# A change to a kernel

A Trainium2 kernel in raw Bass. Each change is traced through the code before it is run; then its result is given, and at the end why.

## The inputs

From the reference program:

~~~python
kernel_name = 'mk_flamingo_gated_d4_seqx_r8_b2e90d'
~~~

The reference program's inputs, by name, type and shape:

~~~text
x: float32 [8, 128, 128]
ctx_1024: float32 [8, 77, 128]
g_xattn: float32 [4]
g_ffn: float32 [4]
L0_xattn_W: float32 [128, 128]
L0_xattn_b: float32 [128]
L0_ffn_clip_x: float32 [1]
L0_ffn_clip_down: float32 [1]
L0_ffn_w_gate: float32 [352, 128]
L0_ffn_w_up: float32 [352, 128]
L0_ffn_w_down: float32 [128, 352]
L1_xattn_Wq: float32 [128, 128]
L1_xattn_bq: float32 [128]
L1_xattn_Wk: float32 [128, 128]
L1_xattn_bk: float32 [128]
L1_xattn_Wv: float32 [128, 128]
L1_xattn_bv: float32 [128]
L1_xattn_Wo: float32 [128, 128]
L1_xattn_bo: float32 [128]
L1_ffn_w_gate: float32 [512, 128]
L1_ffn_w_up: float32 [512, 128]
L1_ffn_w_down: float32 [128, 512]
L2_xattn_w_sim: float32 [384]
L2_xattn_b_sim: float32 [1]
L2_xattn_W_qv: float32 [512, 128]
L2_xattn_b_qv: float32 [128]
L2_ffn_w_gate: float32 [352, 128]
L2_ffn_w_up: float32 [352, 128]
L2_ffn_w_down: float32 [128, 352]
L3_xattn_w_q: float32 [128, 128]
L3_xattn_w_k: float32 [128, 128]
L3_xattn_w_v: float32 [128, 128]
L3_xattn_w_o: float32 [128, 128]
L3_ffn_W_in: float32 [128, 512]
L3_ffn_b_in: float32 [512]
L3_ffn_W_out: float32 [512, 128]
L3_ffn_b_out: float32 [128]
~~~

## The kernel

This version passes the check below. Parts that the changes do not touch are left out, as marked.

~~~python
from contextlib import ExitStack
import concourse.bass as bass
from concourse import mybir
F32 = mybir.dt.float32
BF16 = mybir.dt.bfloat16
ALU = mybir.AluOpType
ACT = mybir.ActivationFunctionType
AX = mybir.AxisListType
P = 128
B = 8
HB = B // 2
HT = HB * P
# ... lines 13 to 15 left out
I1 = 512
ROUND = 12582912.0
ROUND_HALVES = 6291456.0
EPS = 1e-5
QUAD = 32
GROUPS = ((0, 2), (2, 6), (6, 10))
# ... lines 22 to 27 stand in the diff
        self.e = P // heads
        self.per_quad = QUAD // self.e
        self.ub = unit_batches
        self.units = B // unit_batches
        self.cols = self.per_quad * S
        self.width = heads * S
# ... lines 34 to 41 left out
    def piece_of_scores(self, sb4, i):
        if self.ub == 2:
            half = sb4[:, :, i * self.cols:(i + 1) * self.cols]
        else:
            half = sb4[:, 2 * i:2 * i + 2, 0:self.cols]
        return half.rearrange("p j (h s) -> p j h s", s=S)
H1 = Heads(8, 2)
H3 = Heads(16, 1)
UPDATES = [2, 2, H1.units, B, 2, 2, H3.units, 3]
# ... lines 51 to 53 left out
def z_count(l, g):
    return HB * (2 * sum(k not in PLAIN for k in range(l)) + g + 1)
# ... lines 56 to 59 left out
N_PLACE1, N_PLACE3 = placements(H1), placements(H3)
def flamingo_stack(nc, x, ctx_in, g_xattn, g_ffn,
# ... lines 62 to 65 left out
    with ExitStack() as ctx:
        def sb(name, shape, dt=F32):
            return ctx.enter_context(nc.sbuf_tensor(name, shape, dt))
        def bank(name, shape=(P, 512), dt=F32):
            return ctx.enter_context(nc.psum_tensor(name, list(shape), dt))
        X = sb("X", [P, B, P])
        Z = sb("Z", [P, B, P])
        ZT = sb("ZT", [P, B, P])
        ZQ = sb("ZQ", [P, B, P])
        ZCT = sb("ZCT", [P, B, P], BF16)
        TMP = sb("TMP", [P, B, P])
        stats = sb("stats", [P, B, 6])
        meanvar = sb("meanvar", [P, B, 2])
        veps = sb("veps", [P, B])
        rstd = sb("rstd", [P, B])
        minus_half = sb("minus_half", [P, B])
# ... lines 82 to 84 left out
        ident = sb("ident", [P, P])
# ... lines 86 to 96 left out
        sig = sb("sig", [P, 2])
# ... lines 98 to 100 left out
        HC = sb("HC", [P, 4096], BF16)
        ZC = HC[:, 0:B * P].rearrange("p (b d) -> p b d", b=B)
# ... lines 103 to 119 left out
        WF0c = HC[:, 1024:1792].rearrange("p (c d) -> p c d", c=6)
# ... lines 121 to 125 left out
        WD0c = HC[:, 1792:2176]
        WD0T = sb("WD0T", [P, 3, P], BF16)
        wd0s = sb("wd0s", [P, 1])
        wd0i = sb("wd0i", [P, 1])
        wd0a = sb("wd0a", [P, 1])
        wf0a = sb("wf0a", [P, 6])
        diag = sb("diag", [P, P])
# ... lines 133 to 139 stand in the diff
        gs0 = sb("gs0", [P, 6])
        hm = sb("hm", [P, 8])
        hm1 = sb("hm1", [P, B])
        WQ1 = sb("WQ1", [P, P])
        WK1 = sb("WK1", [P, P])
# ... lines 145 to 153 left out
        hmask1 = sb("hmask1", [P, H1.per_quad])
        hmask3 = sb("hmask3", [P, H3.per_quad])
        KT1 = A2[:, 0 * B * S:1 * B * S].rearrange("p (b s) -> p b s", b=B)
        KB1 = sb("KB1", [P, B, H1.per_quad, S])
        KT3 = A2[:, 1 * B * S:2 * B * S].rearrange("p (b s) -> p b s", b=B)
        KB3 = sb("KB3", [P, B, H3.per_quad, S])
        V1 = sb("V1", [S, B, H1.n, H1.e + 1])
        V3 = sb("V3", [S, B, H3.n, H3.e + 1])
        VC1 = sb("VC1", [P, B, H1.ch, 3 * (H1.e + 1)])
        VC3 = sb("VC3", [P, B, H3.ch, 3 * (H3.e + 1)])
        QT = TMP
# ... lines 165 to 167 left out
        rcu = sb("rcu", [P, 2 * H1.n])
# ... lines 169 to 200 left out
        be = sb("be", [B, 2, P])
# ... lines 202 to 218 left out
        F4T = HC[:, :].bitcast(F32)[:, 0:2 * W4]
        WF2Q = WF2[:, :, :].rearrange("p k s -> p (k s)")
        H2T = A2[:, :].rearrange("p (b c d) -> p b c d", b=B, c=3)
        H2P = [WF1[:, :, :].rearrange("p (b c) d -> p b (c d)", b=HB),
               SG[:, 0:HB * 384].rearrange("p (b d) -> p b d", b=HB)]
# ... lines 224 to 229 stand in the diff
        bin3 = sb("bin3", [P, 4])
        WOUT = sb("WOUT", [P, 4, P])
        WOUTd = sb("WOUTd", [P, 4, P])
        wouta = sb("wouta", [P, 4])
        wouts = sb("wouts", [P, 4])
# ... lines 235 to 238 left out
        SBK = [SB4[:, i, :] for i in range(4)]
        TB = [bank(f"TB{i}") for i in range(2)]
        OB = [bank(f"OB{i}") for i in range(2)]
# ... lines 242 to 244 left out
        def signal(name):
            return ctx.enter_context(nc.semaphore(name))
# ... lines 247 to 295 left out
        s_g_pm = signal("g_pm")
        s_g_rows = signal("g_rows")
        s_gates_act = signal("gates_act")
        s_gelu = signal("gelu")
        s_gu = signal("gu")
# ... lines 301 to 328 left out
        s_ln_aggr = signal("ln_aggr")
# ... lines 330 to 338 left out
        s_rstd = signal("rstd")
# ... lines 340 to 374 left out
        s_wint = signal("wint")
# ... lines 376 to 384 left out
        s_x_ready = signal("x_ready")
        s_x_biased = signal("x_biased")
        s_xb = signal("xb")
        s_z_q = signal("z_q")
        s_z_ready = signal("z_ready")
# ... lines 390 to 396 stand in the diff
        s_zt_codes = signal("zt_codes")
        block = ctx.enter_context(nc.Block())
        @block.sync
        def _(eng):
            def load(dst, src, name):
                eng.dma_start(dst, src).then_inc(name, 16)
            def load_x(g):
                load(X[:, g * HB:(g + 1) * HB, :],
# ... lines 405 to 424 left out
            for k, w in enumerate((a3_wq, a3_wk, a3_wv, a3_wo)):
# ... lines 426 to 468 left out
            for n, (b0, b1) in enumerate(LAST):
                eng.wait_ge(s_x_ready, XR[7] + n + 1)
                eng.dma_start(out[b0:b1, :, :].rearrange("b t d -> t b d"),
                              TMP[:, b0:b1, :]).then_inc(s_out_stored, 16)
            eng.wait_ge(s_out_stored, 16 * len(LAST))
        @block.gpsimd
        def _(eng):
            v = nc.gpsimd
            steps = [0]
            def step(ins):
                steps[0] += 1
                ins.then_inc(s_pool_step, 1)
            def settle():
                eng.wait_ge(s_pool_step, steps[0])
# ... lines 483 to 493 left out
            v.tensor_copy(identb[:, :], ident[:, :]).then_inc(s_consts, 1)
            v.tensor_scalar(centre[:, :], ident[:, :], -1.0 / P, None, ALU.add).then_inc(s_centre, 1)
            v.memset(PN[:, :, S:S + 1], 1.0).then_inc(s_pn_ones, 1)
            def rsqrt(l, g):
                b = slice(g * HB, (g + 1) * HB)
                eng.wait_ge(s_ln_aggr, HB * (2 * l + g + 1))
                step(v.tensor_scalar(veps[:, b], meanvar[:, b, 1], EPS, None, ALU.add))
                settle()
                v.tensor_tensor(rstd[:, b], veps[:, b], minus_half[:, b], ALU.pow).then_inc(s_rstd, 1)
            def rsqrt_and_guard(l, g, least, name):
                b = slice(g * HB, (g + 1) * HB)
                eng.wait_ge(s_ln_aggr, HB * (2 * l + g + 1))
                step(v.tensor_scalar(vtiny[:, b], meanvar[:, b, 1], EPS, least * least, ALU.add, ALU.mult))
                settle()
                v.tensor_tensor(dtiny[:, b], vtiny[:, b], plus_half[:, b], ALU.pow).then_inc(name, 1)
                step(v.tensor_scalar(veps[:, b], meanvar[:, b, 1], EPS, None, ALU.add))
                settle()
                v.tensor_tensor(rstd[:, b], veps[:, b], minus_half[:, b], ALU.pow).then_inc(s_rstd, 1)
# ... lines 512 to 518 left out
            v.memset(SP[:, :, :].rearrange("p u (b k) -> p (u b) k", b=2)[:, :, H1.width:H1.pad], 0.0).then_inc(s_pads, 1)
            v.memset(V1[:, :, :, H1.e:H1.e + 1], 1.0).then_inc(s_v_ones, 1)
            v.memset(V3[:, :, :, H3.e:H3.e + 1], 1.0).then_inc(s_v_ones, 1)
# ... lines 522 to 531 left out
            def add_bias(row, gate, normalised):
                step(v.tensor_tensor(row[:, :], row[:, :], tg[:, gate:gate + 1].to_broadcast([P, P]), ALU.mult))
                settle()
                eng.wait_ge(s_z_ready, normalised)
                v.tensor_tensor(X[:, :, :], X[:, :, :], row[:, :].unsqueeze(1).to_broadcast([P, B, P]),
                                ALU.add).then_inc(s_x_biased, 1)
# ... lines 538 to 557 left out
            step(v.tensor_tensor(WIN[:, :, :], WINT[:, :, :], wini[:, :].unsqueeze(2).to_broadcast([P, 4, P]), ALU.mult))
# ... lines 559 to 561 left out
            for op in (ALU.add, ALU.subtract):
# ... lines 563 to 571 left out
            block_keys(H3, KT3, KB3, hmask3, s_kb3, 4)
            rsqrt(4, 0)
            rsqrt(4, 1)
            eng.wait_ge(s_ld_qv, 32)
            add_bias(bqv, 2, z_count(4, 1))
# ... lines 577 to 587 left out
                v.tensor_tensor(dst, r, m, ALU.mult).then_inc(s_f4_done, 1)
            rsqrt_and_guard(5, 1, 1e-12, s_f4_tiny)
            fp4_times_scale(1, ZQ[:, HB:B, :].rearrange("p b (k s) -> p (b k) s", s=16), HB * P // 16)
            for q in range(3):
                if q == 2:
                    eng.wait_ge(s_h_ready, 22)
# ... lines 594 to 604 stand in the diff
        @block.scalar
        def _(eng):
            act = nc.scalar.activation
            def evac(dst, src, name):
                act(dst, src, ACT.Copy).then_inc(name, 1)
            eng.wait_ge(s_consts, 1)
            flat = VC1[:, :, :, :].rearrange("p b c k -> p (b c k)")
            evac(flat, zero[:, 0:1].to_broadcast(list(flat.shape)), s_v_zero)
            def half(t, g):
                return t[:, g * HB:(g + 1) * HB, :]
            def cols(bank_, n=P, count=HB):
                return bank_[:, 0:count * n].rearrange("p (b d) -> p b d", d=n)
            def z_transposed(l, g):
                eng.wait_ge(s_zt_psum, ZTN[l] + g + 1)
                evac(half(ZT, g), cols(TB[g]), s_zt)
            def context(g):
                eng.wait_ge(s_ct_psum, g + 1)
                evac(half(CT, g), TB[g][:, 0:HB * S].rearrange("p (b s) -> p b s", s=S), s_ct)
            def tokens(g):
                eng.wait_ge(s_zt_psum, g + 1)
                evac(half(ZT, g), cols(OB[g]), s_zt)
# ... lines 626 to 630 left out
            def exponentials(g):
                eng.wait_ge(s_s_sub, g + 1)
                eng.wait_ge(s_rstd, g + 1)
                for b in range(g * HB, (g + 1) * HB):
                    act(PR[:, b, :], PR[:, b, :], ACT.Exp, scale=rstd[:, b:b + 1]).then_inc(s_a0_exp, 1)
            def first_values(g):
                eng.wait_ge(s_u0_psum, g + 1)
                evac(U0[0:S, g * HB:(g + 1) * HB, :], OB[g][0:S, :].rearrange("p (b d) -> p b d", d=P), s_u0)
# ... lines 639 to 641 left out
            def rectified(g):
                eng.wait_ge(s_a0_o, g + 1)
                act(half(TMP, g), cols(OB[g]), ACT.Relu).then_inc(s_a0_relu, 1)
# ... lines 645 to 657 left out
            act(clip_e[:, :], clips[:, :], ACT.Exp, scale=-1.0).then_inc(s_gates_act, 1)
# ... lines 659 to 682 left out
            def z_transposed_for_codes(k, banks=TB):
                for g in range(2):
                    eng.wait_ge(s_zc_psum, k + g + 1)
                    evac(half(ZT, g), cols(banks[g]), s_zt_codes)
# ... lines 687 to 694 left out
            for k in range(2):
                act(WF1r[:, 512 * k:512 * (k + 1)], WF1[:, 4 * k:4 * k + 4, :].rearrange("p c d -> p (c d)"),
                    ACT.Copy, scale=wscale[:, k:k + 1], bias=ROUND).then_inc(s_wf1_sum, 1)
# ... lines 698 to 702 left out
            act(bq1s[:, :], bq1[:, :], ACT.Copy, scale=float(H1.e) ** -0.5).then_inc(s_act_step, 1)
            for n in range(6):
# ... lines 705 to 708 left out
                eng.wait_ge(s_gu, n + 1)
                act(SG[0:r, n * HT:(n + 1) * HT], SBK[2 * (n % 2)][0:r, :],
                    ACT.Silu, scale=gs0[0:r, c:c + 1]).then_inc(s_silu, 1)
# ... lines 712 to 718 left out
                if n == 3:
                    act(WF1r[:, 1024:1536], WF1[:, 8:12, :].rearrange("p c d -> p (c d)"),
                        ACT.Copy, scale=wscale[:, 2:3], bias=ROUND).then_inc(s_wf1_sum, 1)
# ... lines 722 to 725 left out
            act(WF1c[:, :, :].rearrange("p c d -> p (c d)"), WF1r[:, 0:1536], ACT.Copy,
                bias=-ROUND).then_inc(s_wf1_code, 1)
            for n in range(6):
# ... lines 729 to 733 left out
                act(HC[0:r, n * HT:(n + 1) * HT], HQ[0:r, n * HT:(n + 1) * HT],
                    ACT.Copy, bias=-ROUND).then_inc(s_h_code, 1)
# ... lines 736 to 746 left out
            def less_mean(l, g, batches=None):
                for b in batches or range(g * HB, (g + 1) * HB):
                    eng.wait_ge(s_ln_aggr, 2 * HB * l + b + 1)
                    act(Z[:, b, :], X[:, b, :], ACT.Identity, scale=-1.0,
                        bias=meanvar[:, b, 0:1]).then_inc(s_z_ready, 1)
            def attention(l, hd, qscale, qbias, obias, units_before, early=None, between=None, behind=None):
# ... lines 753 to 755 left out
                def queries(g):
                    eng.wait_ge(s_qt_psum, 2 * (l // 4) + g + 1)
                    src = cols((TB[0] if l == 2 else SBK[1], OB[1])[g])
                    if qbias is not None:
                        eng.wait_ge(s_act_step, 1)
                        act(half(QT, g), src, ACT.Identity, bias=qbias, scale=qscale).then_inc(s_qt, 1)
                    else:
                        act(half(QT, g), src, ACT.Copy, scale=qscale).then_inc(s_qt, 1)
# ... lines 764 to 769 left out
                for k in range(hd.units + 2):
                    n = units_before + k
                    if k < hd.units:
                        if l == 6:
                            eng.wait_ge(s_rstd, 2 * l + k // HB + 1)
                        for i in range(2):
                            eng.wait_ge(s_a_sub, 2 * n + i + 1)
                            part = SP[:, k % 2, hd.piece_at(i):hd.piece_at(i) + PIECE]
                            if l == 6:
                                act(part, part, ACT.Exp, scale=rstd[:, k:k + 1]).then_inc(s_a_exp, 1)
# ... lines 780 to 805 left out
                    if l == 2 and k == 0:
                        eng.wait_ge(s_wf2_n, 1)
                        act(W2A, W2N, ACT.Abs, scale=4194304.0).then_inc(s_wf2_abs, 1)
# ... lines 809 to 813 left out
            def z_codes_transposed(g):
                eng.wait_ge(s_zc_psum, 2 + g + 1)
                evac(half(ZCT, g), TBb[g][:, 0:HT].rearrange("p (b d) -> p b d", d=P), s_zct)
            def silu1(b):
                eng.wait_ge(s_f1_gs, b // HB + 1)
                eng.wait_ge(s_gu, 6 + b + 1)
                act(SG[:, b * 512:(b + 1) * 512], SBK[2 * (b % 2)][:, :], ACT.Silu,
                    scale=gs1[:, b:b + 1]).then_inc(s_silu, 1)
            def scale1(n):
                eng.wait_ge(s_f1_cs, n + 1)
                for b in ((0, 1), (2, 3), (4, 5), (6,), (7,))[n]:
                    act(HQ[:, b * 512:(b + 1) * 512], H[:, b * 512:(b + 1) * 512], ACT.Copy,
                        scale=cs1[:, b:b + 1], bias=ROUND).then_inc(s_f1_q, 1)
            def codes1(b):
                eng.wait_ge(s_h1t_psum, b + 1)
                act(HC[:, b * 512:(b + 1) * 512], TB[b % 2][:, :], ACT.Copy,
                    bias=-ROUND).then_inc(s_h1_code_late, 1)
# ... lines 831 to 863 left out
            for g in range(2):
                eng.wait_ge(s_pt_psum, 2 + g + 1)
                evac(half(PT, g)[0:S], SBK[2 + g][0:S, :].rearrange("p (b d) -> p b d", d=P), s_pt)
            eng.wait_ge(s_kb3, B)
            for g in range(2):
                eng.wait_ge(s_hq_psum, g + 1)
                evac(half(HQT, g), cols(OB[g]), s_hqt)
            def f4_abs(n, nb):
                at = slice(n % 2 * W4, n % 2 * W4 + nb * 16)
                eng.wait_ge(s_f4_n, n + 1)
                act(F4A[:, at], F4N[:, at], ACT.Abs, scale=4194304.0).then_inc(s_f4_abs, 1)
            def silu2(batches):
                for b in batches:
                    eng.wait_ge(s_gu, 14 + b + 1)
                    act(SG[:, b * I0:(b + 1) * I0], SBK[2 * (b % 2)][:, 0:I0], ACT.Silu).then_inc(s_silu, 1)
            def h2_transposed(batches):
                for b in batches:
                    eng.wait_ge(s_h2t_psum, b + 1)
                    evac(H2T[:, b, :, :], cols(TB[b % 2], count=3), s_h2t)
            less_mean(5, 0)
            eng.wait_ge(s_wf2_psum, 1)
            evac(WF2T[:, 0:4, :], cols(SBK[2]), s_wf2t)
            eng.wait_ge(s_wf2_psum, 2)
            evac(WF2T[:, 4:6, :], cols(SBK[3], count=2), s_wf2t)
            f4_abs(0, HB * P // 16)
            less_mean(5, 1)
            eng.wait_ge(s_wf2_psum, 3)
            eng.wait_ge(s_pads, 1)
            evac(WD2T[:, 0:2, :], cols(OB[0], count=2), s_wf2t)
            evac(WD2T[0:96, 2, :], OB[0][0:96, 2 * P:3 * P], s_wf2t)
# ... lines 894 to 900 stand in the diff
            silu2(range(2, 4))
            f4_abs(2, NB4)
            silu2(range(4, 6))
            f4_abs(3, NB4)
            silu2(range(6, 8))
            f4_abs(4, NB4)
            h2_transposed(range(0, 4))
            f4_abs(5, NB4)
            nc.scalar.preload_act_table(ACT.Exp)
            h2_transposed(range(4, 6))
# ... lines 911 to 917 stand in the diff
                eng.wait_ge(s_gu, 22 + n + 1)
                act(H[:, n * HT:(n + 1) * HT], SBK[n % 4][:, :], ACT.Gelu,
                    scale=gs3[:, c:c + 1], bias=bin3[:, c:c + 1]).then_inc(s_gelu, 1)
            eng.wait_ge(s_f3_qi, 1)
            for n in range(4, 8):
                act(SG[:, n * HT:(n + 1) * HT], H[:, n * HT:(n + 1) * HT],
                    ACT.Copy, scale=qi[:, 3:4], bias=ROUND).then_inc(s_f3_q, 1)
        @block.vector
        def _(eng):
            v = nc.vector
            ts, tt, stt = v.tensor_scalar, v.tensor_tensor, v.scalar_tensor_tensor
            steps = [0]
            def step(ins):
                steps[0] += 1
                ins.then_inc(s_dve_step, 1)
                return steps[0]
            def settle():
                eng.wait_ge(s_dve_step, steps[0])
            def half(t, g):
                return t[:, g * HB:(g + 1) * HB, :]
            def hb(g):
                return slice(g * HB, (g + 1) * HB)
            def cols(bank_, n=P, count=HB):
                return bank_[:, 0:count * n].rearrange("p (b d) -> p b d", d=n)
            def absmax(dst, src, axis=AX.X):
                return v.tensor_reduce(dst, src, axis, ALU.max, apply_absolute_value=True)
            def mean_and_variance(g):
                settle()
                for b in range(g * HB, (g + 1) * HB):
                    v.bn_aggr(meanvar[:, b, :], stats[:, b, :]).then_inc(s_ln_aggr, 1)
# ... lines 948 to 955 left out
            def normalise(l, g):
                eng.wait_ge(s_rstd, 2 * l + g + 1)
                for b in range(g * HB, (g + 1) * HB):
                    ts(Z[:, b, :], X[:, b, :], meanvar[:, b, 0:1], rstd[:, b:b + 1],
                       ALU.subtract, ALU.mult).then_inc(s_z_ready, 1)
# ... lines 961 to 966 left out
            def global_max(k, src, axis):
                absmax(pm[:, 0:1], src, axis).then_inc(s_g_pm, 1)
# ... lines 969 to 981 left out
           mask[:, :], ident[:, :].rearrange("p (q h e) -> p h q e", q=4, e=hd.e), AX.XY, ALU.add).then_inc(s_hmasks, 1)
            def softmax_in(g, n):
# ... lines 984 to 986 left out
                tt(half(PR, g), cols(SBK[g], S),
                   mx[:, hb(g)].unsqueeze(2).to_broadcast([P, HB, S]), ALU.subtract).then_inc(s_s_sub, 1)
# ... lines 989 to 994 left out
            def softmax_inverse(g, done):
                eng.wait_ge(s_dve_step, done)
                return step(v.reciprocal(rc[:, hb(g)], sm[:, hb(g)]))
            def softmax_times(g, done):
                eng.wait_ge(s_dve_step, done)
# ... lines 1000 to 1003 left out
            def rounded_wd0():
# ... lines 1005 to 1007 left out
                ts(diag[:, :], ident[:, :], wd0s[:, 0:1], None, ALU.mult).then_inc(s_wf0_code, 1)
# ... lines 1009 to 1012 left out
                ts(WD0c[:, 0:I0], WD0q[:, :], ROUND, ROUND, ALU.add, ALU.subtract).then_inc(s_wf0_code, 1)
            def added0(g):
                eng.wait_ge(s_gates_act, 2)
                eng.wait_ge(s_a0_relu, g + 1)
                stt(half(X, g), half(TMP, g), tg[:, 0:1], half(X, g), ALU.mult, ALU.add).then_inc(s_x_ready, 1)
# ... lines 1018 to 1038 left out
            eng.wait_ge(s_z_ready, z_count(1, 0))
            step(absmax(pm[:, 1:2], half(Z, 0), AX.XY))
            eng.wait_ge(s_dve_step, scaled_f0)
            ts(WF0c[:, :, :], WF0q[:, :, :], ROUND, ROUND, ALU.add, ALU.subtract).then_inc(s_wf0_code, 1)
            normalise(1, 1)
            eng.wait_ge(s_z_ready, z_count(1, 1))
            step(absmax(gm2[:, 0:1], half(Z, 1), AX.XY))
            settle()
            tt(pm[:, 0:1], gm2[:, 0:1], pm[:, 1:2], ALU.max).then_inc(s_g_pm, 1)
# ... lines 1048 to 1057 left out
            for g in range(2):
                eng.wait_ge(s_zt_codes, g + 1)
# ... lines 1060 to 1063 left out
                ts(half(ZCT, g), half(ZQ, g), ROUND, None, ALU.subtract).then_inc(s_zct0, 1)
# ... lines 1065 to 1078 left out
            absmax(pm[:, 0:1], hm[:, 0:6], AX.X).then_inc(s_g_pm, 1)
            eng.wait_ge(s_wf1_sum, 6)
            ts(WF1r[:, 0:1536], WF1r[:, 0:1536], ROUND + 1.0, ROUND - 1.0, ALU.min, ALU.max).then_inc(s_wf1_round, 1)
# ... lines 1082 to 1091 left out
            def rounded(n, scaled_done):
                r = I0C[n % 3]
                eng.wait_ge(s_dve_step, scaled_done)
                ts(HQ[0:r, n * HT:(n + 1) * HT], SG[0:r, n * HT:(n + 1) * HT], -128.0, ROUND,
                   ALU.max, ALU.add).then_inc(s_f0_q, 1)
            done = scaled(0)
            for n in range(6):
# ... lines 1099 to 1102 left out
                done = after
            eng.wait_ge(s_wf0t, 4)
            for g in range(2):
# ... lines 1106 to 1109 left out
                tt(half(X, g), half(TMP, g), half(X, g), ALU.add).then_inc(s_x_ready, 1)
# ... lines 1111 to 1113 left out
            def attention(l, hd, units_before, first_half, behind, between):
                gate = l // 2
                def update(u):
# ... lines 1117 to 1121 left out
                    stt(X[:, b, :], OB[1][:, 256:256 + hd.ub * P].rearrange("p (b d) -> p b d", d=P),
                        tg[:, gate:gate + 1], X[:, b, :], ALU.mult, ALU.add).then_inc(s_x_ready, 1)
# ... lines 1124 to 1134 left out
                def maxima_and_differences(u):
# ... lines 1136 to 1141 left out
                    def top(i):
                        step(v.tensor_reduce(most(i), hd.piece_of_scores(SB4, i), AX.X, ALU.max))
                        return steps[0]
                    def less(i, top_done):
                        eng.wait_ge(s_dve_step, top_done)
                        at = hd.piece_at(i)
                        tt(SP[:, u % 2, at:at + PIECE].rearrange("p (j h s) -> p j h s", j=rows, s=S),
                           hd.piece_of_scores(SB4, i),
                           most(i).unsqueeze(3).to_broadcast([P, rows, hd.per_quad, S]),
                           ALU.subtract).then_inc(s_a_sub, 1)
# ... lines 1152 to 1155 left out
                def stats_of_unit(u):
                    eng.wait_ge(s_x_ready, XR[l] + u + 1)
                    for b in range(u * hd.ub, (u + 1) * hd.ub):
                        step(v.bn_stats(stats[:, b, :], X[:, b, :]))
                for k in range(-1, hd.units + 2):
                    if k + 1 < hd.units:
# ... lines 1162 to 1164 left out
                    if k + 1 < hd.units:
                        between(k + 1)
                    if k == hd.units:
                        first_half()
                    if 2 <= k <= hd.units:
                        divide(k - 1)
                    if k >= 2:
                        update(k - 2)
# ... lines 1173 to 1181 stand in the diff
            def weights_between(u):
                if u == 0:
                    settle()
                    step(ts(w2s, w2a, 1.0 / 6.0, 1e-12, ALU.mult, ALU.max))
                    settle()
# ... lines 1187 to 1190 left out
                if u == 1:
                    eng.wait_ge(s_winr, 1)
                    step(absmax(wina[:, :], WINT[:, :, :]))
                    eng.wait_ge(s_ld_f3, 112)
                    step(absmax(wouta[:, :], WOUT[:, :, :]))
# ... lines 1196 to 1204 left out
            def largest_z(g):
                eng.wait_ge(s_z_ready, z_count(3, g))
                return step(absmax(am1[:, hb(g)], half(Z, g)))
            def z_scale(g, done):
                eng.wait_ge(s_f1_tiny, g + 1)
                eng.wait_ge(s_dve_step, done)
                return step(stt(qd1[:, hb(g)], am1[:, hb(g)], 1.0 / 127.0, dtiny[:, hb(g)], ALU.mult, ALU.max))
            def z_inverse(g, done):
                eng.wait_ge(s_dve_step, done)
                return step(v.reciprocal(qi1[:, hb(g)], qd1[:, hb(g)]))
            def z_times(g, done):
                eng.wait_ge(s_dve_step, done)
                return step(tt(half(ZQ, g), half(Z, g), qi1[:, hb(g)].unsqueeze(2).to_broadcast([P, HB, P]), ALU.mult))
            def z_codes(g, done):
                eng.wait_ge(s_dve_step, done)
                ts(half(ZC, g), half(ZQ, g), ROUND, ROUND, ALU.add, ALU.subtract).then_inc(s_z_q, 1)
            def gate_factor1(g):
                eng.wait_ge(s_rstd, 6 + g + 1)
                b = hb(g)
                stt(gs1[:, b], qd1[:, b], wneg[:, 0:1], rstd[:, b], ALU.mult, ALU.mult).then_inc(s_f1_gs, 1)
            def limits1(g):
                eng.wait_ge(s_rstd, 6 + g + 1)
# ... lines 1227 to 1248 left out
            def guarded1(n, done):
                eng.wait_ge(s_dve_step, done)
                return step(stt(hr1[:, pieces(n)], hm1[:, pieces(n)], 1.0 / 127.0, lim1[:, pieces(n)],
                                ALU.mult, ALU.max))
            def code_scale1(n, done):
                eng.wait_ge(s_dve_step, done)
                v.reciprocal(cs1[:, pieces(n)], hr1[:, pieces(n)]).then_inc(s_f1_cs, 1)
            def codes1(b):
                eng.wait_ge(s_h1t_psum, b + 1)
                ts(HC[:, b * 512:(b + 1) * 512], TB[b % 2][:, :], ROUND, None, ALU.subtract).then_inc(s_h1_code, 1)
# ... lines 1259 to 1261 left out
            def update1(b):
                at = b % HB if b < HB + 2 else b - (HB + 2)
                bank_ = OB[1] if HB <= b < HB + 2 else OB[0]
                stt(X[:, b, :], bank_[:, at * P:(at + 1) * P], co1[:, b:b + 1], X[:, b, :],
                    ALU.mult, ALU.add).then_inc(s_x_ready, 1)
# ... lines 1267 to 1300 left out
            ts(R2T[:, :, :], CT[:, :, :], w3col[:, 2:3], w3col[:, 0:1], ALU.mult, ALU.add).then_inc(s_r2t, 1)
# ... lines 1302 to 1331 left out
            ts(be[:, 0, :], TB[0][0:B, 0:P], bm[:, 0:1], None, ALU.subtract).then_inc(s_bt_sub, 1)
# ... lines 1333 to 1342 left out
            def z_times_hq(g):
                eng.wait_ge(s_hqt, g + 1)
                tt(half(ZHT, g), half(HQT, g), half(ZT, g), ALU.mult).then_inc(s_zht, 1)
            def added_weights(g):
                for b in range(g * HB, (g + 1) * HB):
                    stt(WAD[:, b, :], WQV[:, 3, :], hcT[:, b:b + 1], WQV[:, 0, :],
                        ALU.mult, ALU.add).then_inc(s_wad, 1)
# ... lines 1350 to 1362 left out
            def fp4_top(n):
                at, src = fp4_blocks(n)
                if n < 2:
                    eng.wait_ge(s_z_ready, z_count(5, n))
# ... lines 1367 to 1369 left out
            def fp4_scale(n, done):
                at, _ = fp4_blocks(n)
                eng.wait_ge(s_dve_step, done)
# ... lines 1373 to 1378 left out
            def fp4_spread(n, done):
                eng.wait_ge(s_f4_tiny, n + 1)
                eng.wait_ge(s_dve_step, done)
                return step(stt(by_token(f4m, n), by_token(f4a, n), 1.0 / 6.0, per_token(dtiny, n),
                                ALU.mult, ALU.max))
            def fp4_z_scale(n):
                eng.wait_ge(s_rstd, 10 + n + 1)
                return step(tt(by_token(f4s, n), by_token(f4m, n), per_token(rstd, n), ALU.mult))
            def fp4_inverse(n, done):
                at, _ = fp4_blocks(n)
                eng.wait_ge(s_dve_step, done)
                return step(v.reciprocal(f4i[:, at], (f4m if n < 2 else f4s)[:, at]))
            def fp4_numbers(n, done):
                at, src = fp4_blocks(n)
                nb = at.stop - at.start
                eng.wait_ge(s_dve_step, done)
                tt(F4N[:, at.start * 16:at.stop * 16].rearrange("p (k s) -> p k s", s=16), src,
                   f4i[:, at].unsqueeze(2).to_broadcast([P, nb, 16]), ALU.mult).then_inc(s_f4_n, 1)
            def fp4_round(n, nb):
# ... lines 1398 to 1401 left out
                stt(F4N[:, at], F4A[:, at], ROUND_HALVES, F4T[:, at], ALU.max, ALU.subtract).then_inc(s_f4_r, 1)
# ... lines 1403 to 1406 left out
            def added4(g):
                eng.wait_ge(s_a2_y, g + 1)
                stt(half(X, g), cols(SBK[g]), tg[:, 2:3], half(X, g), ALU.mult, ALU.add).then_inc(s_x_ready, 1)
            def token_stats(l, b):
                return step(v.bn_stats(stats[:, b, :], X[:, b, :]))
            def added5(g):
                eng.wait_ge(s_f2_o, g + 1)
                stt(half(X, g), cols(OB[g]), tg[:, 6:7], half(X, g), ALU.mult, ALU.add).then_inc(s_x_ready, 1)
# ... lines 1415 to 1443 left out
            scale = fp4_scale(2, top)
            inverse = fp4_inverse(2, scale)
# ... lines 1446 to 1448 left out
            for q in range(1, 4):
                top = fp4_top(2 + q)
                scale = fp4_scale(2 + q, top)
                inverse = fp4_inverse(2 + q, scale)
# ... lines 1453 to 1461 left out
            for i in range(2):
                at = W4 + i * I0
                tt(H2P[1][:, 2 + i, 0:I0].rearrange("p (k s) -> p k s", s=16),
# ... lines 1465 to 1467 left out
            def second_inputs(u):
                if u == 0:
                    added5(1)
                if u == 1:
                    stats_of(6, 1, XR[6])
            def first_half_f3():
# ... lines 1474 to 1497 stand in the diff
            settle()
            global_max(3, hm[:, :], AX.X)
            step(ts(qs[:, 3:4], gm[:, 3:4], 1e-8, 1.0 / 32767.0, ALU.max, ALU.mult))
            settle()
            v.reciprocal(qi[:, 3:4], qs[:, 3:4]).then_inc(s_f3_qi, 1)
            eng.wait_ge(s_f3_qi, 1)
            def code3(n):
                ts(HQ[:, n * HT:(n + 1) * HT], SG[:, n * HT:(n + 1) * HT], ROUND, None,
                   ALU.subtract).then_inc(s_f3_code, 1)
            def scaled3(n):
                return step(ts(SG[:, n * HT:(n + 1) * HT], H[:, n * HT:(n + 1) * HT], qi[:, 3:4], ROUND,
                               ALU.mult, ALU.add))
            done = scaled3(0)
            for n in range(4):
                after = scaled3(n + 1) if n < 3 else None
                eng.wait_ge(s_dve_step, done)
                code3(n)
                done = after
# ... lines 1516 to 1521 left out
            for n, (b0, b1) in enumerate(LAST):
                eng.wait_ge(s_f3_o, n + 1)
                stt(TMP[:, b0:b1, :], cols((OB[0], OB[1], TB[0])[n], count=b1 - b0), hscale[:, 1:2], XB[:, b0:b1, :], ALU.mult, ALU.add).then_inc(s_x_ready, 1)
        @block.tensor
        def _(eng):
            mm = nc.tensor.matmul
            tr = nc.tensor.transpose
            def half(t, g):
                return t[:, g * HB:(g + 1) * HB, :]
            def halves(g):
                return [(i, g * HB + i) for i in range(HB)]
            def keep_busy(n, bank_):
                for _ in range(n):
                    mm(bank_[:, :], identb[:, :], identb[:, :].unsqueeze(1).to_broadcast([P, 4, P]),
                       start=True, stop=True)
            eng.wait_ge(s_consts, 1)
            keep_busy(4, OB[1])
            def transpose_z(l, g, n, src=None, name=s_z_ready, sig=s_zt_psum, banks=TB):
                eng.wait_ge(name, n)
                for i, b in halves(g):
                    last = tr(banks[g][:, i * P:(i + 1) * P], (src or Z)[:, b, :], ident[:, :])
                last.then_inc(sig, 1)
# ... lines 1544 to 1580 left out
            mm(SBK[0][:, P:2 * P], W0[:, :], centre[:, :], start=True, stop=True).then_inc(s_w0t_psum, 1)
# ... lines 1582 to 1619 left out
            def global_max(k):
                eng.wait_ge(s_g_pm, k + 1)
# ... lines 1622 to 1627 left out
            mm(SBK[2][:, 0:3], ones[:, :], wsum[:, :], start=True, stop=True).then_inc(s_wf1_mean, 1)
# ... lines 1629 to 1642 left out
            for g in range(2):
                eng.wait_ge(s_zt_codes, g + 1)
                values_of(WV1[:, :], OB[g], g)
            def transpose_wd0():
# ... lines 1647 to 1651 left out
                mm(TB[1][:, 256:256 + P], ones[:, :], diag[:, :], start=True, stop=True).then_inc(s_wf0_psum, 1)
# ... lines 1653 to 1655 left out
            for n in range(6):
# ... lines 1657 to 1668 left out
                mm(SBK[2 * (n % 2) + 1][0:r, :], WF0T[:, 3 + c, 0:r], rhs, start=True, stop=True).then_inc(s_gu, 1)
# ... lines 1670 to 1700 left out
            def attention(l, hd, wq, wo, kb, kname, vc, vname, vcount, units_before, x_before, behind=None):
# ... lines 1702 to 1721 left out
                if l == 2:
                    eng.wait_ge(s_x_ready, XR[2])
                    mm(OB[0][:, 0:P], ones[0:1, :], bout[:, :], start=True, stop=True).then_inc(s_tbo_psum, 1)
# ... lines 1725 to 1815 left out
            def transpose_z_codes(g):
                eng.wait_ge(s_z_q, g + 1)
                eng.wait_ge(s_a_te, 3 * H1.units)
                for i, b in halves(g):
                    last = tr(TBb[g][:, i * P:(i + 1) * P], ZC[:, b, :], identb[:, :])
                last.then_inc(s_zc_psum, 1)
# ... lines 1822 to 1824 left out
            def gate_up1(batches):
                for b in batches:
                    if b == 0:
                        eng.wait_ge(s_a_sub, 2 * H1.units)
# ... lines 1829 to 1834 left out
                    mm(SBK[2 * (b % 2) + 1][:, :], ZCT[:, b, :], WF1T[:, 4:8, :].rearrange("p c d -> p (c d)"),
                       start=True, stop=True).then_inc(s_gu, 1)
# ... lines 1837 to 1852 left out
            def down1(b):
                if b == 0:
                    eng.wait_ge(s_a_on, H1.units)
# ... lines 1856 to 1914 left out
            tr(TB[0][0:B, 0:P], mxc[:, :], ident[:, :]).then_inc(s_bt_row, 1)
# ... lines 1916 to 1919 left out
            tr(TB[1][:, 0:B], bt[:, :], ident[0:B, 0:B]).then_inc(s_bt_col, 1)
# ... lines 1921 to 1962 left out
            for b in range(B):
# ... lines 1964 to 1980 left out
                mm(SBK[2 * (b % 2) + 1][:, 2 * P:I0], ZT[:, b, :], WF2T[:, 5, 0:96], start=True, stop=True).then_inc(s_gu, 1)
# ... lines 1982 to 1989 left out
            eng.wait_ge(s_wint, 1)
            def last_of_f2(b):
# ... lines 1992 to 2005 left out
                for c in range(3):
                    last = tr(TB[b % 2][:, c * P:(c + 1) * P], H2P[b // HB][:, b % HB, c * P:(c + 1) * P], ident[:, :])
# ... lines 2008 to 2015 left out
                down2(B - 1)
            eng.wait_ge(s_w3q, 1)
            attention(6, H3, W3T[:, 0, :], W3T[:, 3, :], KB3, s_kb3, VC3, s_vc3_placed, 16 * N_PLACE3,
                      H1.units, XR[6], end_of_f2)
            eng.wait_ge(s_a_sub, 2 * (H1.units + H3.units))
# ... lines 2021 to 2039 stand in the diff
            keep_busy(7, SBK[0])
            eng.wait_ge(s_x_ready, XR[7])
            for c in range(4):
                eng.wait_ge(s_f3_code, c + 1)
                if c == 0:
                    eng.wait_ge(s_f3_qi, 1)
                for i in range(HB):
                    last = mm(OB[0][:, i * P:(i + 1) * P], HQ[:, c * HT + i * P:c * HT + (i + 1) * P],
# ... lines 2048 to 2050 left out
            for i in range(HB):
                for c in range(4):
                    at = (4 + c) * HT + i * P
                    last = mm((OB[1], TB[0])[i // 2][:, i % 2 * P:(i % 2 + 1) * P], HQ[:, at:at + P], WOUTd[:, c, :],
# ... lines 2055 to 2077 left out
~~~

## The check

Each version is built for the chip and then run in the instruction-level simulator with its race detector on. The run must end, and the outputs must be finite and agree with the reference within bounds. A version can fail by a data race, a semaphore race, a deadlock, NaN or inf, wrong values, a read of memory that it has not written, or a refusal by the build. The simulator fills memory that was never written with NaN and refuses most reads of bytes that still belong to an earlier tile. The race detector takes semaphore waits and drains, with what follows from them, as order. Queue order serves between TensorE's matmuls and transposes, except in the row-tile case below; on another engine it does not order a compute instruction's write after an earlier compute instruction's read, whatever the distance. It also counts as data races, when nothing orders them, two engines on one PSUM bank and 32-partition quadrant, reads included; two matmuls from different row tiles of one tiling mode into one bank and quadrant; and two Pool instructions in which different Q7 cores both read or both write the same 16 partitions, the cores being counted from each operand's start partition. A wait on an engine's compute instruction covers its earlier compute instructions. Most reads of SBUF or PSUM bytes last written under another tensor's name are refused, padding included.

## Change 1, to the kernel above

~~~diff
--- before.py
+++ after.py
@@ -22,6 +22,7 @@
 NCH = 10
 LAST = ((0, HB), (HB, HB + 2), (HB + 2, B))
 PIECE = 8 * S
+PARTS7 = ((HB, HB + 2), (HB + 2, HB + 3), (HB + 3, B))
 class Heads:
     def __init__(self, heads, unit_batches):
         self.n = heads
@@ -133,7 +134,7 @@
         wd0row = sb("wd0row", [P, P])
         pm = sb("pm", [P, 2])
         gm = sb("gm", [P, 4])
-        gm2 = sb("gm2", [P, 1])
+        gm2 = sb("gm2", [P, 3])
         qs = sb("qs", [P, 4])
         qi = sb("qi", [P, 4])
         hscale = sb("hscale", [P, 2])
@@ -224,6 +225,13 @@
         WIN = sb("WIN", [P, 4, P])
         gs3 = sb("gs3", [P, 4])
         WINT = sb("WINT", [P, 4, P])
+        WINTC = WINT[:, :, :].rearrange("p c d -> p (c d)").bitcast(BF16)[:, 0:4 * P].rearrange("p (c d) -> p c d", c=4)
+        Z16 = HC[:, 2 * B * P:3 * B * P].bitcast(mybir.dt.int16)
+        ZLOW = Z16.bitcast(mybir.dt.uint8).rearrange("p (n two) -> p n two", two=2)[:, :, 0]
+        ZHIGH = Z16.bitcast(mybir.dt.int8).rearrange("p (n two) -> p n two", two=2)[:, :, 1]
+        ZLC = HC[:, 0:B * P]
+        ZHC = HC[:, B * P:2 * B * P]
+        away = sb("away", [P, 1])
         wina = sb("wina", [P, 4])
         wins = sb("wins", [P, 4])
         wini = sb("wini", [P, 4])
@@ -390,7 +398,9 @@
         s_zc_psum = signal("zc_psum")
         s_zct = signal("zct")
         s_zct0 = signal("zct0")
-        s_zct3 = signal("zct3")
+        s_z16 = signal("z16")
+        s_z_low = signal("z_low")
+        s_z_high = signal("z_high")
         s_zht = signal("zht")
         s_zt = signal("zt")
         s_zt_psum = signal("zt_psum")
@@ -594,11 +604,16 @@
                     v.memset(H2P[1][:, :, I0:384], 0.0).then_inc(s_pads, 1)
                 b = 2 * q % HB
                 fp4_times_scale(2 + q, H2P[q // 2][:, b:b + 2, 0:I0].rearrange("p b (k s) -> p b k s", s=16), NB4)
-            for l in range(6, 8):
-                rsqrt(l, 0)
-                rsqrt(l, 1)
+            rsqrt(6, 0)
+            rsqrt(6, 1)
+            rsqrt(7, 0)
+            for b0, b1 in PARTS7:
+                eng.wait_ge(s_ln_aggr, HB * 14 + b1)
+                step(v.tensor_scalar(veps[:, b0:b1], meanvar[:, b0:b1, 1], EPS, None, ALU.add))
+                settle()
+                v.tensor_tensor(rstd[:, b0:b1], veps[:, b0:b1], minus_half[:, b0:b1], ALU.pow).then_inc(s_rstd, 1)
+            eng.wait_ge(s_gelu, 2)
             eng.wait_ge(s_x_ready, XR[7])
-            eng.wait_ge(s_z_ready, z_count(7, 1))
             eng.wait_ge(s_tbo, 1)
             v.tensor_tensor(XB[:, :, :], X[:, :, :],
                             tbo[:, :].unsqueeze(1).to_broadcast([P, B, P]), ALU.add).then_inc(s_xb, 1)
@@ -894,7 +909,7 @@
             evac(W3T[:, 0, :], OB[0][:, 3 * P:4 * P], s_w3q)
             z_transposed(5, 0)
             eng.wait_ge(s_win_psum, 1)
-            evac(WINT[:, :, :], cols(OB[1]), s_wint)
+            evac(WINTC, cols(OB[1]), s_wint)
             f4_abs(1, HB * P // 16)
             silu2(range(0, 2))
             z_transposed(5, 1)
@@ -911,7 +926,8 @@
             attention(6, H3, float(H3.e) ** -0.5, None, None, H1.units,
                       behind=lambda: h2_transposed(range(6, 8)))
             nc.scalar.preload_act_table(ACT.Gelu)
-            z_transposed_for_codes(4)
+            eng.wait_ge(s_z16, 1)
+            act(ZHC[:, 0:HT], ZHIGH[:, 0:HT], ACT.Copy, scale=256.0).then_inc(s_z_high, 1)
             eng.wait_ge(s_f3_gs, 1)
             for n in range(8):
                 g, c = divmod(n, 4)
@@ -1173,9 +1189,14 @@
                         stats_of_unit(k - 2)
                         if (k - 1) * hd.ub == HB:
                             mean_and_variance(0)
+                        if l == 6 and k - 2 > HB:
+                            settle()
+                            for b in ((HB, HB + 1), (HB + 2,), (HB + 3,))[k - 3 - HB]:
+                                v.bn_aggr(meanvar[:, b, :], stats[:, b, :]).then_inc(s_ln_aggr, 1)
                     if k == hd.units:
                         behind()
-                mean_and_variance(1)
+                if l == 2:
+                    mean_and_variance(1)
             eng.wait_ge(s_ld_f2, 80)
             step(absmax(w2a, WF2[:, :, :]))
             normalise(2, 1)
@@ -1474,24 +1495,52 @@
                 normalise(7, 0)
                 eng.wait_ge(s_z_ready, z_count(7, 0))
                 step(absmax(pm[:, 1:2], half(Z, 0), AX.XY))
-            attention(6, H3, H1.units, first_half_f3, lambda: None, second_inputs)
-            normalise(7, 1)
-            eng.wait_ge(s_z_ready, z_count(7, 1))
-            step(absmax(gm2[:, 0:1], half(Z, 1), AX.XY))
-            settle()
-            tt(pm[:, 0:1], gm2[:, 0:1], pm[:, 1:2], ALU.max).then_inc(s_g_pm, 1)
+            def normalised7(n):
+                b0, b1 = PARTS7[n]
+                eng.wait_ge(s_rstd, 15 + n + 1)
+                for b in range(b0, b1):
+                    ts(Z[:, b, :], X[:, b, :], meanvar[:, b, 0:1], rstd[:, b:b + 1],
+                       ALU.subtract, ALU.mult).then_inc(s_z_ready, 1)
+            def largest7(n):
+                b0, b1 = PARTS7[n]
+                eng.wait_ge(s_z_ready, z_count(7, 0) + b1 - HB)
+                step(absmax(gm2[:, n:n + 1], Z[:, b0:b1, :], AX.XY))
+            def fifth_and_sixth():
+                normalised7(0)
+                largest7(0)
+            attention(6, H3, H1.units, first_half_f3, fifth_and_sixth, second_inputs)
+            last = B - 1
+            eng.wait_ge(s_ln_aggr, HB * 14 + B)
+            step(ts(TMP[:, last, :], X[:, last, :], meanvar[:, last, 0:1], None, ALU.subtract))
+            settle()
+            step(absmax(away[:, 0:1], TMP[:, last, :]))
+            normalised7(1)
+            largest7(1)
+            settle()
+            step(tt(gm2[:, 0:1], gm2[:, 0:1], gm2[:, 1:2], ALU.max))
+            settle()
+            step(tt(pm[:, 1:2], gm2[:, 0:1], pm[:, 1:2], ALU.max))
+            settle()
+            eng.wait_ge(s_rstd, 18)
+            stt(pm[:, 0:1], away[:, 0:1], rstd[:, last:B], pm[:, 1:2], ALU.mult, ALU.max).then_inc(s_g_pm, 1)
+            normalised7(2)
             global_max_everywhere(2)
             step(ts(qs[:, 2:3], gm[:, 2:3], 1e-8, 1.0 / 32767.0, ALU.max, ALU.mult))
             settle()
             step(v.reciprocal(qi[:, 2:3], qs[:, 2:3]))
             settle()
-            for g in range(2):
-                eng.wait_ge(s_zt_codes, 2 + g + 1)
-                step(ts(half(ZQ, g), half(ZT, g), qi[:, 2:3], ROUND, ALU.mult, ALU.add))
-            settle()
-            for g in range(2):
-                ts(half(ZT, g), half(ZQ, g), ROUND, None, ALU.subtract).then_inc(s_zct3, 1)
+            def codes7(g):
+                eng.wait_ge(s_zc_psum, 4 + 2 * g + 1)
+                ts(Z16[:, g * HT:(g + 1) * HT], TB[g][:, :], qi[:, 2:3], None, ALU.mult).then_inc(s_z16, 1)
+            def low_bytes(g):
+                eng.wait_ge(s_z16, g + 1)
+                v.tensor_copy(ZLC[:, g * HT:(g + 1) * HT], ZLOW[:, g * HT:(g + 1) * HT]).then_inc(s_z_low, 1)
+            codes7(0)
             ts(gs3[:, :], wins[:, :], qs[:, 2:3], None, ALU.mult).then_inc(s_f3_gs, 1)
+            low_bytes(0)
+            codes7(1)
+            low_bytes(1)
+            ts(ZHC[:, HT:2 * HT], ZHIGH[:, HT:2 * HT], 256.0, None, ALU.mult).then_inc(s_z_low, 1)
             for n in range(8):
                 eng.wait_ge(s_gelu, n + 1)
                 step(absmax(hm[:, n:n + 1], H[:, n * HT:(n + 1) * HT]))
@@ -2021,19 +2070,31 @@
             eng.wait_ge(s_a_on, H1.units + H3.units)
             eng.wait_ge(s_a_te, 3 * (H1.units + H3.units))
             transpose_z(7, 0, z_count(7, 0), sig=s_zc_psum)
-            keep_busy(16, SBK[0])
-            transpose_z(7, 1, z_count(7, 1), sig=s_zc_psum)
+            def transpose_last(b0, b1):
+                eng.wait_ge(s_z_ready, z_count(7, 0) + b1 - HB)
+                for b in range(b0, b1):
+                    last = tr(TB[1][:, (b - HB) * P:(b - HB + 1) * P], Z[:, b, :], ident[:, :])
+                last.then_inc(s_zc_psum, 1)
+            keep_busy(10, SBK[0])
+            transpose_last(HB, HB + 3)
             keep_busy(2, SBK[0])
             global_max(2)
-            keep_busy(5, SBK[0])
+            transpose_last(HB + 3, B)
+            keep_busy(8, SBK[0])
             for n in range(8):
                 g, c = divmod(n, 4)
-                if c == 0:
-                    eng.wait_ge(s_zct3, g + 1)
                 if n >= 4:
                     eng.wait_ge(s_gelu, n - 3)
-                mm(SBK[n % 4][:, :], WINT[:, c, :], half(ZT, g).rearrange("p b t -> p (b t)"),
-                   start=True, stop=True).then_inc(s_gu, 1)
+                if c == 0:
+                    eng.wait_ge(s_z_low, g + 1)
+                for k, codes in enumerate((ZLC, ZHC)):
+                    if c == 0 and k == 1:
+                        eng.wait_ge((s_z_high, s_z_low)[g], (1, 3)[g])
+                    last = mm(SBK[n % 4][:, :], WINTC[:, c, :], codes[:, g * HT:(g + 1) * HT],
+                              start=(k == 0), stop=(k == 1))
+                last.then_inc(s_gu, 1)
+                if n < 7:
+                    keep_busy(1, OB[1])
             eng.wait_ge(s_gelu, 8)
             keep_busy(4, SBK[0])
             global_max(3)
~~~

### Trace

1. The diff, hunk by hunk.
 - `PARTS7` = (4,6), (6,7), (7,8).
 - `gm2` grows from 1 to 3 columns.
 - `WINTC` (bf16 view of `WINT`), `Z16`/`ZLOW`/`ZHIGH`/`ZLC`/`ZHC` (views of `HC`) and a new tensor `away` are added.
 - Semaphore `s_zct3` is dropped; `s_z16`, `s_z_low`, `s_z_high` are added.
 - Pool: `rsqrt(7, 1)` becomes three parts, and the `XB` add waits on `s_gelu` 2 in place of `s_z_ready`.
 - ACT: the W_in evacuation writes `WINTC`; `z_transposed_for_codes(4)` becomes one scaled copy into `ZHC`.
 - DVE: layer 7's second-half `bn_aggr` is split; normalise, maximum and code steps are rewritten.
 - PE: batches 4..7 are transposed as 3+1 into `TB[1]`; each of the eight products becomes two bf16 matmuls, with filler into `OB[1]`.

2. `s_ln_aggr`. H3 has 8 units with `ub` 1, so k runs -1..9. At k=5, `(k - 1) * hd.ub == HB` aggregates batches 0..3: 56 to 60. At k=6, `k - 2 > HB` is 4>4, false. k=7 has index 0, batches 4,5 (62), just after stats of unit 5. k=8 has index 1, batch 6 (63); k=9 has index 2, batch 7 (64). A `settle()` precedes each, covering the `step(v.bn_stats(...))`. Pool waits 60, then `HB * 14 + b1` = 62, 63, 64. For `l == 2`, `mean_and_variance(1)` remains. The counts match.

3. `s_rstd`. Six full layers give 12, `rsqrt(6, ·)` 14, `rsqrt(7, 0)` 15, the parts 16, 17, 18. `normalised7(n)` waits `15 + n + 1` = 16, 17, 18, and the `stt` waits 18. Can `fifth_and_sixth` at k=8 block itself? It needs 16, which needs aggr 62 from k=7, and `first_half_f3` earlier in k=8 needs 15 from aggr 60. Both were issued earlier on DVE, so there is no cycle.

4. Pool write-after-read on `veps` and `rstd`. The earlier reader of `veps[:, 4:8]` is the pow of `rsqrt(6, 1)`, signalled as `s_rstd` 14. ACT waits that count before `act(part, part, ACT.Exp, scale=rstd[:, k:k + 1])` for k≥4. Batch 4's update depends on that exponential, and aggr 62 follows the update. For part (7,8), batch 7's update follows unit 7's exponential. Later parts touch disjoint columns. Each pow follows `settle()`. Ordered.

5. Maximum of batch 7 before its rstd is known. `TMP[:, last, :]` is written after aggr 64. TMP is also QT of layer 6. Could PE still be reading it? Unit 7's scores precede its exponential, value product and update, which DVE has passed. `settle()` stands between the subtraction, `absmax(away...)`, both `tt` steps and the final `stt`. The `stt` forms max(away·rstd, pm1); rstd is positive, so this equals the largest absolute normalised value. `gm2[:, 2:3]` is never read. `s_g_pm` gets one increment, so `global_max(2)` meets 3. `largest7(n)` waits z count base+2 and base+3, reached by its own `normalised7`.

6. PE against DVE for deadlock. `transpose_last(4,7)` needs base+3, given by `normalised7(1)`. `global_max(2)` needs the `stt`. `transpose_last(7,8)` needs `normalised7(2)`, issued by DVE before `global_max_everywhere(2)`. `s_zc_psum` reads 4 after layers 1 and 3 (the removed call used k=4), then 5, 6, 7; `codes7(g)` waits 5 and 7. TB[1] receives blocks 0..2 and then 3, so all 512 columns are written before DVE reads them.

7. Bank conflict on TB. `codes7(0)` reads TB[0] while PE may write TB[1] or SBK[0]: other banks. Does `global_max(2)` write a TB bank? Its bank lies in omitted lines, so nothing is charged there. Even so, its matmuls precede DVE's read of the maximum and therefore `codes7`. Reuse of TB[0] for the last products comes after `s_f3_code`. Reuse of TB[1] by `transpose_last` against ACT's `h2_transposed`: layer 6 units depend on the FFN result through `added5(1)`, which needs those evacuations. The layer 6 evacuations of the transposed probabilities are covered by the `s_a_te` wait above.

8. Filler `keep_busy(1, OB[1])` after n=0..6. The last printed DVE reader of OB[1] is the attention update (`OB[1][:, 256:...]`). PE has waited `s_z_low` 1, later on DVE, and a wait on an instruction covers earlier ones. The next OB[1] user is PE's final product, in queue order. No engine reads it between.

9. `HC` views. Z16 is columns 2048..3071, ZLC 0..1023, ZHC 1024..2047: disjoint, and within 4096. F4T overlaps these bytes. Its last DVE reader increments `s_f4_r` to 6, and DVE itself waits for that count before layer 6's attention, so the overwrite is ordered. ACT's write to ZHC follows `s_z16`. Every byte read was written under `HC` in this phase.

10. Operand legality and values. DVE reads one fp32 PSUM input and writes int16 to SBUF; low and high views read single bytes, which the Trainium skill's SBUF page allows to start anywhere. Is the pair recombined rightly? Low byte as unsigned plus signed high byte times 256 restores int16; 0..255 and multiples of 256 up to 32768 in magnitude are exact in bf16. The largest quotient is about 32767, below 32767.5. The skill does not state the float-to-int16 rounding; truncation would cost one code in 32767, a small error.

11. `WINTC`. ACT writes bf16 into the first half of WINT after Pool and DVE read it, in the same place and after the same wait as before. PE reads only those 512 elements, also under WINT. Exactness needs the W_in codes to fit 8 bits; their scale line is left out. Even bf16 rounding of larger codes would be a relative error near 2^-9.

12. Semaphores of the codes. `s_z16`: 1, 2. `s_z_low`: `low_bytes(0)` 1, `low_bytes(1)` 2, the last `ts` 3. `s_z_high`: 1, by ACT alone. PE waits low 1, high 1, then low 2, low 3. DVE's last `ts` reads Z16's second half after `low_bytes(1)` waited `s_z16` 2. The two matmuls use start on k=0 and stop on k=1, and filler goes elsewhere, so the sum is kept. `s_gu` rises once per n, matching ACT's `22 + n + 1`; banks are reused at n≥4 under `s_gelu` n-3.

13. Pool's `XB` add. Its `s_z_ready` wait is gone; `s_gelu` 2 implies PE passed all transposes and DVE passed normalisation, so the new wait is later. Gelu 2 does not depend on XB. XB's allocation is left out. Removed `s_zct3` and `s_zt_codes` 3, 4 have no printed waiter left.

14. Weighing: counts, orders and views close; what stays open is hidden (XB's place, W_in code range, int16 rounding). The riskiest access is DVE's late read of TB[1] in `codes7(1)`, closed by `s_zc_psum` 7. The forecast is a pass.

Verdict before the run: it passes the check (chance of passing: 83 in 100).

### Result

The version passed the check. It also gave the right result on a Trainium2 chip.

## Why change 1 passed

A near version failed with a semaphore race:

~~~text
SemaphoreRace: DVE (I-1694) increments semaphore 250:z_high from 1 to 2 and is not ordered after PE (I-3084)'s wait for it >= 1, which can be met by Activation (I-796) (incremented it to 1) and also by this update: on hardware the wait may pass after either.
~~~

From that version to this one:

~~~diff
--- before.py
+++ after.py
@@ -402,5 +402,4 @@
         s_z_low = signal("z_low")
         s_z_high = signal("z_high")
-        s_z_away = signal("z_away")
         s_zht = signal("zht")
         s_zt = signal("zt")
@@ -1513,6 +1512,6 @@
             last = B - 1
             eng.wait_ge(s_ln_aggr, HB * 14 + B)
-            ts(TMP[:, last, :], X[:, last, :], meanvar[:, last, 0:1], None, ALU.subtract).then_inc(s_z_away, 1)
-            eng.wait_ge(s_z_away, 1)
+            step(ts(TMP[:, last, :], X[:, last, :], meanvar[:, last, 0:1], None, ALU.subtract))
+            settle()
             step(absmax(away[:, 0:1], TMP[:, last, :]))
             normalised7(1)
@@ -1542,5 +1541,5 @@
             codes7(1)
             low_bytes(1)
-            ts(ZHC[:, HT:2 * HT], ZHIGH[:, HT:2 * HT], 256.0, None, ALU.mult).then_inc(s_z_high, 1)
+            ts(ZHC[:, HT:2 * HT], ZHIGH[:, HT:2 * HT], 256.0, None, ALU.mult).then_inc(s_z_low, 1)
             for n in range(8):
                 eng.wait_ge(s_gelu, n + 1)
@@ -2087,7 +2086,9 @@
                 if n >= 4:
                     eng.wait_ge(s_gelu, n - 3)
-                for k, (codes, done) in enumerate(((ZLC, s_z_low), (ZHC, s_z_high))):
-                    if c == 0:
-                        eng.wait_ge(done, g + 1)
+                if c == 0:
+                    eng.wait_ge(s_z_low, g + 1)
+                for k, codes in enumerate((ZLC, ZHC)):
+                    if c == 0 and k == 1:
+                        eng.wait_ge((s_z_high, s_z_low)[g], (1, 3)[g])
                     last = mm(SBK[n % 4][:, :], WINTC[:, c, :], codes[:, g * HT:(g + 1) * HT],
                               start=(k == 0), stop=(k == 1))
~~~

The easiest place to break was the count that releases PE onto the `ZHC` codes, whose halves come from two engines: ACT writes `ZHC[:, 0:HT]`, DVE `ZHC[:, HT:2 * HT]`.

In the near version both raised `s_z_high`. The message names DVE's increment from 1 to 2 and PE's wait for >= 1, which ACT's increment was meant to meet. DVE's write follows `codes7(1)` and `low_bytes(1)`, and no printed line makes it wait for ACT's copy or for PE's wait. DVE could therefore supply the first count, and PE could read the first half of `ZHC` before ACT wrote it. By the message, PE's wait may pass after either increment on hardware; no chip run of the near version is shown.

Here DVE's copy ends in `.then_inc(s_z_low, 1)`. ACT is the only engine that raises `s_z_high`, so 1 can mean only its half. All three `s_z_low` increments are DVE's, in the order `low_bytes(0)`, `low_bytes(1)`, last `ts`. PE waits `s_z_low` 1, `s_z_high` 1, `s_z_low` 2, `s_z_low` 3, through `(s_z_high, s_z_low)[g], (1, 3)[g]`.

The deciding rule, that no wait may be met by either of two unordered increments, comes from the message; the check only lists a semaphore race among the failures.

The trace in hindsight. Step 12 decided it: "`s_z_high`: 1, by ACT alone", with `s_z_low` 1, 2, 3 from DVE and PE's four waits in the matching order. The last step ranked `codes7(1)`'s read of `TB[1]` as riskiest; that access is sound, but the near version broke at the `ZHC` counts. 

Steps 7, 9, 11 and 13 leaned on left-out lines: the bank of `global_max(2)`, DVE's wait on `s_f4_r`, the W_in scale and the place of `XB`. The pass shows that none of these raised an error in the simulator. The int16 rounding doubt of step 10 and the code range of step 11 are settled only so far as the outputs stayed in bounds, in the simulator and in the reported chip run.

To carry over. When a change divides one operand's production between two engines, list which engine raises each semaphore count; a wait for one engine's half must not be reachable by the other engine's unordered increment.
